# A change to a kernel

A Trainium2 kernel in raw Bass. Each change is traced through the code before it is run; then its result is given, and at the end why.

## The inputs

From the reference program:

~~~python
kernel_name = 'mk_recurrent_d2_jaxref_r8_963ed3'
~~~

The reference program's inputs, by name, type and shape:

~~~text
L0_attn_x: float32 [4, 1024, 128]
L0_attn_qkv_w: float32 [3072, 128]
L0_attn_out_w: float32 [128, 1024]
L0_attn_bias_p: float32 [16, 1, 1]
L0_attn_bias_a: float32 [16, 1, 1]
L0_attn_rope_freqs: float32 [32]
L0_ffn_attn_nw: float32 [128]
L0_ffn_attn_nb: float32 [128]
L0_ffn_wg: float32 [128, 8]
L0_ffn_inter_w: float32 [8, 128, 512]
L0_ffn_inter_b: float32 [8, 512]
L0_ffn_output_w: float32 [8, 512, 128]
L0_ffn_output_b: float32 [8, 128]
L0_ffn_res_inter_w: float32 [128, 512]
L0_ffn_res_inter_b: float32 [512]
L0_ffn_res_output_w: float32 [512, 128]
L0_ffn_res_output_b: float32 [128]
L0_ffn_res_coef: float32 [128, 2]
L1_attn_q_w: float32 [128, 128]
L1_attn_k_w: float32 [128, 128]
L1_attn_v_w: float32 [128, 128]
L1_attn_o_w: float32 [128, 128]
L1_attn_cs_w1: float32 [32, 128]
L1_attn_cs_b1: float32 [32]
L1_attn_cs_w2: float32 [16, 32]
L1_attn_cs_b2: float32 [16]
L1_attn_decay_params: float32 [16, 8]
L1_ffn_gate_W: float32 [8, 128]
L1_ffn_gate_b: float32 [8]
L1_ffn_wi_W: float32 [512, 128]
L1_ffn_wi_b: float32 [512]
L1_ffn_wo_W: float32 [128, 512]
L1_ffn_wo_b: float32 [128]
L1_ffn_lora_A: float32 [8, 4, 128]
L1_ffn_lora_B: float32 [8, 512, 4]
~~~

## The kernel

This version passes the check below. Parts that the changes do not touch are left out, as marked.

~~~python
from contextlib import ExitStack
import math
import concourse.bass as bass
from concourse import mybir
ALU = mybir.AluOpType
ACT = mybir.ActivationFunctionType
AX_X = mybir.AxisListType.X
F32 = mybir.dt.float32
BF16 = mybir.dt.bfloat16
I32 = mybir.dt.int32
U32 = mybir.dt.uint32
P = 128
B, S, D = 4, 1024, 128
NT = B * S // P
BT = S // P
H, DH = 16, 64
G = H // 2
E, F, R = 8, 512, 4
FT = F // P
CAP = B * S // E
# ... lines 21 to 25 left out
DMA = 16
CH = 512
# ... lines 28 to 37 left out
        self.eng, self.sem, self.count = eng, sem, 0
    def link(self, ins):
        self.count += 1
        ins.then_inc(self.sem, 1)
        self.eng.wait_ge(self.sem, self.count)
# ... lines 43 to 46 left out
def row_stats(v, ch, src, st, b, eps, sem_var):
# ... lines 48 to 54 left out
    v.tensor_scalar(st.var[:, n], st.mean_var[:, n, 1], eps, None, ALU.add).then_inc(sem_var, 1)
# ... lines 56 to 66 left out
def prepare(nc, K, io, sb, ps, sem):
    x_in = [sem(f"x_in{b}") for b in range(B)]
    par_in, wg_in, zero_ready, zero_out = sem("par_in"), sem("wg_in"), sem("zero_ready"), sem("zero_out")
    var_ready, norm_ready = sem("var_ready"), sem("norm_ready")
    xn_ready, a_ready, tr_ready, tr_out = sem("xn_ready"), sem("a_ready"), sem("tr_ready"), sem("tr_out")
    ident_ready, logit_ready, max_sub, exp_ready = sem("ident_ready"), sem("logit_ready"), sem("max_sub"), sem("exp_ready")
    hot_ready, pos_ready, tri_ready, iota_ready = sem("hot_ready"), sem("pos_ready"), sem("tri_ready"), sem("iota_ready")
    dve_own, pool_own = sem("prep_dve"), sem("prep_pool")
# ... lines 75 to 80 left out
    lg = sb("logits0", [P, NT, E + 2])
    r1, r2 = sb("route1", [P, NT, E]), sb("route2", [P, NT, E])
    hot = sb("onehot", [P, NT, E])
    io8 = sb("iota8", [P, NT, E])
# ... lines 85 to 92 stand in the diff
    res_in, res_bias_in = sem("res_in"), sem("res_bias_in")
    h_ready, h_out, o_ready, o_out = sem("rh_ready"), sem("rh_out"), sem("ro_ready"), sem("ro_out")
    idx_ready, scat = sem("idx_ready"), sem("scattered")
    tp = [ps(f"prep_t{i}", [P, 2 * CH]) for i in range(2)]
    logit_bank, counts = ps("logit_ps", [P, CH]), ps("count_ps", [P, 2, NT, E])
    lps = logit_bank[:, 0:NT * (E + 2)].rearrange("p (t e) -> p t e", e=E + 2)
    pre, tot = counts[:, 0], counts[:, 1]
    op = [ps(f"res_out_ps{i}", [P, CH // P, D]) for i in range(2)]
# ... lines 101 to 107 stand in the diff
    NW = NT - NV
    vw = [(K.COS, K.SIN)[i // 2][:, i % 2, :].bitcast(BF16).rearrange("p (h a d) -> p h a d", a=2, d=DH) for i in range(4)]
    vb_ready, vb_hi, vb_lo, vb_wr = sem("vb_ready"), sem("vb_hi"), sem("vb_lo"), [sem(f"vb_wr{s}") for s in range(4)]
    vb_ps = [logit_bank[:].rearrange("p (h d) -> p h d", d=DH),
             counts[:].rearrange("p a t e -> p (a t e)").rearrange("p (h d) -> p h d", d=DH)]
# ... lines 113 to 124 left out
    def take_out(act, j):
        act.wait_ge(o_ready, j + 1)
        act.copy(K.G0[:, j * CT:j * CT + CT, :], op[j % 2][:]).then_inc(o_out, 1)
# ... lines 128 to 130 left out
    with nc.Block() as block:
        @block.sync
        def _(sp):
            for b in range(B):
                sp.dma_start(X[:, b * BT:b * BT + BT, :],
                             io["x"][b].rearrange("(t p) d -> p t d", p=P)).then_inc(x_in[b], DMA)
# ... lines 137 to 140 left out
            sp.dma_start(wgc[:, E:E + 2], io["res_coef"]).then_inc(wg_in, DMA)
            sp.dma_start(w1r[:], io["res_inter_w"]).then_inc(res_in, DMA)
# ... lines 143 to 154 stand in the diff
                sp.wait_ge(va_wr[s], DMA * NV // 2)
            sp.wait_ge(scat, DMA * NT)
# ... lines 157 to 159 left out
        def _(g):
            g.memset(K.ident[:], 0.0).then_inc(pool_own, 1)
            g.memset(neg_half[:], -0.5).then_inc(pool_own, 1)
# ... lines 163 to 169 stand in the diff
                            pattern=[[1, P]], channel_multiplier=-1).then_inc(tri_ready, 1)
            g.memset(one_row[:], 1.0).then_inc(tri_ready, 1)
            g.iota(io8[:], pattern=[[0, NT], [1, E]], base=0, channel_multiplier=0,
                   allow_small_or_imprecise_dtypes=True).then_inc(iota_ready, 1)
            def v_low(t):
                for c in range(2):
                    g.wait_ge(va_hi, 2 * t + c + 1)
                    g.tensor_tensor(vt[t % 2][:, v_heads(c), 1, :], v32[c], vt[t % 2][:, v_heads(c), 0, :],
                                    ALU.subtract).then_inc(va_lo, 1)
            def power(b):
                g.wait_ge(var_ready, b + 1)
                g.tensor_tensor(rstds[:, b].rearrange("p m t -> p (m t)"), spread[:, b].rearrange("p m t -> p (m t)"),
                                neg_half[:], ALU.pow).then_inc(pool_own, 1)
                g.wait_ge(pool_own, b + 4)
                g.tensor_tensor(shift[:, b], back[:, b], rstds[:, b, 0], ALU.mult).then_inc(norm_ready, 1)
# ... lines 185 to 189 left out
            power(3)
            for t in range(2, NV):
# ... lines 192 to 198 stand in the diff
                                     oob_is_err=False).then_inc(scat, DMA)
        @block.vector
        def _(v):
            ch = Chain(v, dve_own)
            def stats(b):
                n = slice(b * BT, b * BT + BT)
                v.wait_ge(x_in[b], DMA)
# ... lines 206 to 216 left out
                v.tensor_scalar(spread[:, b, 1], spread[:, b, 1], 1e-12, None, ALU.add).then_inc(var_ready, 1)
            def affine(b):
# ... lines 219 to 221 left out
                v.wait_ge(xn_ready, b + 1)
# ... lines 223 to 226 left out
                v.tensor_tensor(A[:, n, :], A[:, n, :], mid_axis(bbc[:], BT), ALU.add).then_inc(a_ready, 1)
# ... lines 228 to 444 left out
    sp.dma_start(K.w2[s][:], io["output_w"][e].rearrange("(i p) d -> p i d", p=P)).then_inc(K.w_in[s], DMA)
def load_rows(sp, K, e):
# ... lines 447 to 453 stand in the diff
    pos, ang, tn = sb("pos", [P, S]), sb("ang", [P, S]), sb("turns", [P, S])
    half_pi, one_col = sb("half_pi", [P, 1]), sb("one_col", [P, 1])
    sign = sb("rope_sign", [P, 1])
    dist = sb("dist", [H, FLEN])
    bp, ba = sb("bias_p", [H, 1]), sb("bias_a", [H, 1])
    COS, SIN = K.COS, K.SIN
# ... lines 460 to 466 stand in the diff
    dT = [sb(f"dispatched_t{i}", [P, CAP]) for i in range(2)]
    hT = [sb(f"hidden_t{i}", [P, FT, CAP]) for i in range(2)]
    hp = [ps(f"hid_ps{i}", [P, CH]) for i in range(4)]
    op = [ps(f"out_ps{i}", [P, CAP // P, D]) for i in range(2)]
    tp = [ps(f"dt_ps{i}", [P, CH]) for i in range(2)]
    CT = CAP // P
    TABLE_JOB = E - 3
    w1, w2, dx = K.w1, K.w2, K.dx
    with nc.Block() as block:
        @block.sync
        def _(sp):
            sp.dma_start(b1[:], io["inter_b"]).then_inc(bias_in, DMA)
            sp.dma_start(b2[:], io["output_b"].rearrange("e d -> (e d)").partition_broadcast(P)).then_inc(bias_in, DMA)
            sp.dma_start(b2r[:], io["res_output_b"].partition_broadcast(P)).then_inc(bias_in, DMA)
            for i in range(P // (DH // 2)):
# ... lines 482 to 487 stand in the diff
                sp.wait_ge(o_out, e + 1)
                sp.dma_start(K.eout[bass.ts(e, CAP), :].rearrange("(c p) d -> p c d", p=P), eo[e % 2][:]).then_inc(e_wr[e % 2], DMA)
# ... lines 490 to 497 left out
        def _(g):
            g.iota(pos[:], pattern=[[1, S]], base=0, channel_multiplier=0,
                   allow_small_or_imprecise_dtypes=True).then_inc(pos_made, 1)
            g.iota(dist[:], pattern=[[1, FLEN]], base=-(S - 1), channel_multiplier=0,
                   allow_small_or_imprecise_dtypes=True).then_inc(pos_made, 1)
            g.memset(half_pi[:], math.pi / 2).then_inc(pos_made, 1)
            g.memset(one_col[:], 1.0).then_inc(pos_made, 1)
            g.memset(sign[:], 1.0).then_inc(pos_made, 1)
# ... lines 506 to 511 stand in the diff
                pe.wait_ge(K.d_in[e % RING], DMA * (e // RING + 1))
                if e >= 2:
                    pe.wait_ge(dt_out, e - 1)
                for c in range(CT):
                    mm = pe.transpose(tp[e % 2][:, c * P:c * P + P], dx[e % RING][:, c, :], K.ident[:])
# ... lines 517 to 545 left out
        def _(act):
            act.wait_ge(bias_in, 3 * DMA)
            for e in range(E):
                for i in range(FT):
                    act.wait_ge(h_ready, FT * e + i + 1)
                    if e >= 2 and i == 0:
                        act.wait_ge(o_ready, e - 1)
# ... lines 553 to 558 stand in the diff
                        act.activation(COS[:, k, :], tn[:, ::step], ACT.Sin, bias=half_pi[:, 0:1], scale=-1.0).then_inc(sin_out, 1)
                    act.wait_ge(ln_arg, 1)
                    act.activation(dist[:], dist[:], ACT.Ln, bias=one_col[0:H, 0:1], scale=ba[:, 0:1]).then_inc(ln_out, 1)
        @block.vector
        def _(v):
            ch = Chain(v, own)
# ... lines 565 to 574 left out
            def angles():
                v.wait_ge(pos_made, 7)
                v.wait_ge(fr_in, 4 * DMA)
# ... lines 578 to 586 left out
            def distances():
                v.wait_ge(bp_in, 2 * DMA)
# ... lines 589 to 592 left out
            def tables():
                v.wait_ge(ln_out, 1)
                v.tensor_scalar(dist[:], dist[:], bp[:, 0:1], None, ALU.mult).then_inc(f_ready, 1)
# ... lines 596 to 601 left out
            for e in range(E):
# ... lines 603 to 611 left out
                if e >= 2:
                    v.wait_ge(e_wr[s], DMA * (e // 2))
                v.tensor_tensor(eo[s][:], op[s][:], mid_axis(b2[:, e * D:e * D + D], CT), ALU.add).then_inc(o_out, 1)
                if e == TABLE_JOB + 1:
# ... lines 616 to 623 stand in the diff
    rq = [sb(f"rotated{i}", [P, 2, CH]) for i in range(4)]
    parts = [sb(f"qk_parts{i}", [P, 4, CH], BF16) for i in range(4)]
    pp = [ps(f"proj_ps{i}", [P, 4, CH]) for i in range(2)]
    NC = S // CH
    XNT = K.XNT
# ... lines 629 to 632 left out
    NJ = B * NC
# ... lines 634 to 642 left out
    def rope(v, gi, j):
# ... lines 644 to 646 left out
        v.wait_ge(qk_ready, gi * NJ + (j + 1))
        v.tensor_tensor(q4[:, :, 1, :], q4[:, :, 1, :], SIN[:, :, cs], ALU.mult).then_inc(turned, 1)
        v.tensor_tensor(t1[s][:], q4[:, :, 0, :], COS[:, :, cs], ALU.mult).then_inc(turned, 1)
        v.wait_ge(lo_ready, gi * NJ + max(j, 1))
        v.wait_ge(turned, gi * (2 * NJ) + 2 * (j + 1))
        v.tensor_tensor(rq[r][:], q4[:, :, 1, :], t1[s][:], ALU.add).then_inc(pair, 1)
    def hi_part(act, gi, j):
        s = j % 4
        act.wait_ge(pair, gi * NJ + (j + 3))
        act.wait_ge(qk_wr[s], gi * (DMA * NJ // 4) + (DMA * (j // 4) + 1))
        act.copy(parts[s][:, 0::2, :], rq[s][:]).then_inc(hi_ready, 1)
    def lo_part(g, gi, j):
        s = j % 4
        g.wait_ge(hi_ready, gi * NJ + (j + 1))
        g.tensor_tensor(parts[s][:, 1::2, :], rq[s][:], parts[s][:, 0::2, :], ALU.subtract).then_inc(lo_ready, 1)
    def write(act, gi, j):
        b, c, s = j // NC, j % NC, j % 4
        act.wait_ge(lo_ready, gi * NJ + (j + 2 + LEAD))
        act.dma_start(K.qkscr[bass.ds(gi + b * G, 1), :, :, c * CH:c * CH + CH].rearrange("o p k c -> (o p) k c"),
                      parts[s][:]).then_inc(qk_wr[s], DMA)
    with nc.Block() as block:
        @block.sync
        def _(sp):
            with sp.Fori(0, G // 2 - 1) as gh:
                for r in range(2):
                    sp.wait_ge(qk_ready, gh * (2 * NJ) + (r + 1) * NJ)
                    sp.dma_start(wqk[r][:], io["wqk"][bass.ds(gh * 2 + (r + 2), 1)].rearrange("o p k m -> (o p) k m")).then_inc(wqk_in[r], DMA)
            for s in range(4):
                sp.wait_ge(qk_wr[s], DMA * NJ // 4 + 1)
# ... lines 676 to 679 left out
        def _(g):
            def gather(t):
                g.indirect_dma_start(out=K.MOE[:, t, :], out_offset=None, in_=K.eout,
                                     in_offset=bass.IndirectOffsetOnAxis(K.gather_idx[:, t:t + 1], 0),
                                     bounds_check=E * CAP - 1, oob_is_err=False).then_inc(gath, DMA)
            def mix(b):
                n = slice(b * BT, b * BT + BT)
                g.tensor_tensor(K.MOE[:, n, :], K.MOE[:, n, :], last_axis(K.coef_moe[:, n], D), ALU.mult).then_inc(mixed, 1)
            def mix_in(b):
                n = slice(b * BT, b * BT + BT)
                g.wait_ge(mixed, b + 1)
                g.tensor_tensor(K.G0[:, n, :], K.G0[:, n, :], K.MOE[:, n, :], ALU.add).then_inc(mix_ready, 1)
            for gi in range(G):
                for j, b, c in jobs():
                    lo_part(g, gi, j)
                    n = gi * NJ + j
# ... lines 696 to 706 stand in the diff
        @block.vector
        def _(v):
            for _ in range(2):
                v.nop().then_inc(pair, 1)
            v.nop().then_inc(lo_ready, LEAD + 1)
            with v.Fori(0, G) as gi:
# ... lines 713 to 715 left out
        def _(act):
            for s in range(4):
                act.nop().then_inc(qk_wr[s], 1)
            def step(gi, u, there):
                if there(u + LEAD):
# ... lines 721 to 731 stand in the diff
                for r in range(2):
                    pe.wait_ge(wqk_in[r], gh * DMA + DMA)
                    for j, b, c in jobs():
                        s = j % 2
                        pe.wait_ge(pair, gh * (2 * NJ) + (r * NJ + j + 1))
                        x, lo = XNT[:, b * S:b * S + S], c * CH
# ... lines 738 to 741 left out
def load_scores_in(sp, K, ix, s):
    q = K.qkscr[bass.ds(ix % B * G + ix // B, 1)].rearrange("o p k c -> (o p) k c")
    rows = slice(s * DH, s * DH + DH)
    sp.dma_start(K.QS[s][0:DH, :], q[rows, 0, :]).then_inc(K.qk_in[s], DMA)
    sp.dma_start(K.QS[s][DH:P, :], q[rows, 1, :]).then_inc(K.qk_in[s], DMA)
    sp.dma_start(K.KS[s][0:DH, :], q[rows, 2, :]).then_inc(K.qk_in[s], DMA)
    sp.dma_start(K.KS[s][DH:P, :], q[rows, 2, :]).then_inc(K.qk_in[s], DMA)
    sp.dma_start(K.KL[s][0:DH, :], q[rows, 3, :]).then_inc(K.qk_in[s], DMA)
    sp.dma_start(K.KL[s][DH:P, :], q[rows, 3, :]).then_inc(K.qk_in[s], DMA)
def load_table(sp, K, g, s):
    tab = bass.AP(tensor=K.fscr.tensor, offset=(g * 2 + s) * FLEN, ap=[[1, P], [1, TAB]])
# ... lines 753 to 780 stand in the diff
    sp_ = [ps(f"score_ps{i}", [P, S]) for i in range(2)]
# ... lines 782 to 791 left out
    NI = B * G
    U = 2 * BT
    LV = 2
    LS, LE, LT = LV + 11, LV + 10, LV + 9
# ... lines 796 to 806 left out
    with nc.Block() as block:
        @block.sync
        def _(sp):
            def load_v(ix, s):
# ... lines 811 to 813 left out
                sp.dma_start(VV[s][:], v).then_inc(v_in[s], DMA)
            def lo_turn(it, n):
                r = n % U
                sp.wait_ge(low_made, at(it, U, n + 1))
                if n % BT == 0 and not (isinstance(it, int) and it == 0):
                    sp.wait_ge(pv_ready, at(it, 2, n // BT - 1))
                sp.sem_inc(add_begun, 1)
                sp.dma_start(LO[:, r, :, :], LQ[n % NL][:], transpose=True).then_inc(lo_in[n % NL], DMA)
            def units(g, b, last=False):
                it = g * B + b
                for n in range(U):
                    lo_turn(it, n)
                    s = n // BT
                    if n % BT == 2 and not (isinstance(it, int) and it == 0):
                        sp.wait_ge(op_ready, at(it, 4, 2 * (s + 1) - 4))
                        load_v(it, s)
                    if n in (BT, U - 1) and not (last and b == B - 1):
                        s = n // (U - 1)
                        sp.wait_ge(s_ready, at(it, U, BT * (s + 1)))
                        sp.wait_ge(biased, at(it, U, BT * (s + 1)))
                        load_scores_in(sp, K, it + 1, s)
                        if b == B - 1:
# ... lines 836 to 842 stand in the diff
                for b in range(B):
# ... lines 844 to 849 stand in the diff
                s, t, k = n // BT % 2, n % BT, n // U
                if t == 0:
                    pe.wait_ge(qk_in[s], at(it, 6 * DMA, 6 * DMA * (k + 1)))
                if not (isinstance(it, int) and it == 0 and n < 2):
                    pe.wait_ge(biased, at(it, U, n - 1))
                o, q = sp_[n % 2], slice(t * P, t * P + P)
# ... lines 856 to 859 left out
                mm.then_inc(s_ready, 1)
            def turn(it, n):
                pe.wait_ge(exped, at(it, U, n + 1))
# ... lines 863 to 867 left out
            def by_v(it, hh, j):
                h = hh % 2
                if j == 0:
                    pe.wait_ge(v_in[h], at(it, DMA, DMA * (hh // 2 + 1)))
                    copied(pe, it, BT * hh + BT - 2)
                    copied(pe, it, BT * hh + BT - 1)
                if j == HI_STEPS:
                    for i in range(NL):
                        pe.wait_ge(lo_in[i], at(it, DMA * U // NL, DMA * BT // NL * (hh + 1)))
# ... lines 877 to 879 left out
                for k in range(j % 2 * 4, j % 2 * 4 + 4):
# ... lines 881 to 884 left out
                    else:
                        for c in range(2):
                            r = BT * h + 4 * c
                            mm = pe.matmul(ov[c][c * DH:c * DH + DH], VV[h][:, k, 0:DH], LO[:, r:r + 4, k, :],
                                           start=False, stop=(k == BT - 1), skip_group_check=True)
                if j == V_STEPS - 1:
# ... lines 891 to 897 stand in the diff
                    for k in range(4):
                        q = slice(k * P, k * P + P)
# ... lines 900 to 902 left out
                    mm.then_inc(op_ready, 1)
            def step(it, u, there):
                n = u + LV
                if there(u + LS):
                    scores(it, u + LS)
                if there(u + LT):
                    turn(it, u + LT)
                if there(n) and n % BT == PROJ_STEP:
# ... lines 911 to 917 stand in the diff
            def bias_max(it, n):
                s, t = n // BT % 2, n % BT
                v.wait_ge(s_ready, at(it, U, n + 1))
                if t == 0:
                    v.wait_ge(tab_in[s], (it + n // U) // B * DMA + DMA)
                if not (isinstance(it, int) and it == 0 and n < 2):
                    v.wait_ge(exped, at(it, U, n - 1))
                j = t * P
                v.memset(gate[:, n % 2:n % 2 + 1], 0.0)
                v.tensor_tensor_reduce(SB[n % 2][:], sp_[n % 2][:], TB[s][:, j:j + S], -1.0, 3.0e38,
                                       ALU.add, ALU.min, neg_max[:, n % 16:n % 16 + 1]).then_inc(biased, 1)
            def invert(it, hh):
                h = hh % 2
# ... lines 931 to 941 stand in the diff
                v.wait_ge(turned, at(it, U, n + 1))
                v.tensor_copy(PT[:, n % U, :, :], tp[n % 2][:]).then_inc(hi_dve, 1)
            def take_out(it, hh):
                v.wait_ge(pv_ready, at(it, 2, hh + 1))
                v.tensor_copy(OH[1][:], ov[1][:].rearrange("p t q -> p (t q)")).then_inc(ot_hi[1], 1)
                for c in range(2):
                    v.wait_ge(ot_hi[c], at(it, 2, hh + 1))
                    v.tensor_tensor(OL[c][:], ov[c][:].rearrange("p t q -> p (t q)"), OH[c][:],
                                    ALU.subtract).then_inc(ot_ready[c], 1)
            def scale_share(it, hh):
                h = hh % 2
                v.wait_ge(recip, at(it, 2, hh + 1))
                for c in range(2):
                    v.wait_ge(op_ready, at(it, 4, 2 * hh + c + 1))
                    v.wait_ge(added, at(it, 4, 2 * hh + c + 1))
                    v.tensor_tensor(SH[c][:], ov[c][:], last_axis(inv[:, BT * h + 4 * c:BT * h + 4 * c + 4], D),
                                    ALU.mult).then_inc(scaled, 1)
# ... lines 959 to 966 stand in the diff
                    bias_max(it, u + LS)
                if there(n) and j == V_STEPS - 1:
                    invert(it, hh)
                if there(n) and j == PROJ_STEP:
# ... lines 971 to 980 stand in the diff
                act.wait_ge(biased, at(it, U, n + 1))
                if not (isinstance(it, int) and it == 0 and n < NP):
                    act.wait_ge(turned, at(it, U, n - NP + 1))
                    act.wait_ge(low_made, at(it, U, n - NP + 1))
# ... lines 985 to 989 left out
            def untile(it, n):
                if n % BT == 0 and not (isinstance(it, int) and it == 0 and n < U):
                    act.wait_ge(pv_ready, at(it, 2, n // BT - 1))
                act.wait_ge(turned, at(it, U, n + 1))
                act.copy(PT[:, n % U, :, :], tp[n % 2][:]).then_inc(hi_act, 1)
            def take_out(it, hh):
                act.wait_ge(pv_ready, at(it, 2, hh + 1))
                act.copy(OH[0][:], ov[0][:].rearrange("p t q -> p (t q)")).then_inc(ot_hi[0], 1)
# ... lines 998 to 1007 left out
        def _(g):
            def low(it, n):
                g.wait_ge(exped, at(it, U, n + 1))
                if not (isinstance(it, int) and it == 0 and n < NL):
                    g.wait_ge(lo_in[n % NL], at(it, DMA * U // NL, DMA * (n // NL)))
                g.tensor_tensor(LQ[n % NL][:], PR[n % NP][:], PRB[n % NP], ALU.subtract).then_inc(low_made, 1)
            def add_share(it, h, c):
# ... lines 1015 to 1017 left out
                acc = K.SACC[:, row:row + 4, :] if isinstance(row, int) else K.SACC[:, bass.ds(row, 4), :]
                g.tensor_tensor(acc, acc, SH[c][:], ALU.add).then_inc(added, 1)
            def step(it, u, there):
                if there(u + LT):
                    low(it, u + LT)
# ... lines 1023 to 1044 stand in the diff
    io8, r1, hot, col = sb("iota8_1", [P, NT, E]), sb("route1_1", [P, NT, E]), sb("onehot1", [P, NT, E]), sb("cols1", [P, 2, NT])
    wz_in, iota_ready = sem("wz_in"), sem("iota1_ready")
# ... lines 1047 to 1060 left out
    X, XN, X1, XNT = K.X, K.XN, K.X, K.XNT
# ... lines 1062 to 1069 left out
        out = [(0, i) for i in range(FIRST, NA)] if b == 0 and f == 0 else []
        return out + ([(b + 1, i) for i in range(*AT[f])] if b + 1 < B else [])
# ... lines 1072 to 1087 stand in the diff
            sp.dma_start(gb[:], io["gate_b"].partition_broadcast(P)).then_inc(wz_in, DMA)
            for dst, src in ((lbf[0:ER, :], io["lora_b"]), (lbf[ER:2 * ER, :], io["lora_b"]), (lbf[2 * ER:3 * ER, :], io["lora_b"]),
# ... lines 1090 to 1093 left out
            sp.wait_ge(K.fin_in, 7 * DMA)
        @block.vector
# ... lines 1096 to 1103 stand in the diff
                v.nop().then_inc(xn_ready, 1)
            lg = ZL[:, :, 0:E]
            def best_gate():
# ... lines 1107 to 1110 left out
                v.tensor_tensor(lg, lg, last_axis(col[:, 0, :], E), ALU.subtract).then_inc(max_sub, 1)
# ... lines 1112 to 1129 left out
            def scan(b, f):
# ... lines 1131 to 1136 left out
                v.tensor_tensor(pj[n % 2][:], pj[n % 2][:], KT[:, b % 2, :], ALU.mult).then_inc(kv_ready, 1)
                v.wait_ge(kv_ready, n + 1)
# ... lines 1139 to 1148 stand in the diff
            for b in range(B):
                for f in range(FE):
# ... lines 1151 to 1162 left out
        def _(g):
# ... lines 1164 to 1167 left out
            def rstd(b):
                n = slice(b * BT, b * BT + BT)
                g.wait_ge(var_ready, b + 1)
                g.tensor_tensor(st.rstd[:, n], st.var[:, n], neg_half[:, n], ALU.pow).then_inc(rstd_ready, 1)
            def join(b):
# ... lines 1173 to 1185 stand in the diff
                    n = b * FE + f
                    g.wait_ge(scanned, n + 1)
# ... lines 1188 to 1191 left out
                    g.tensor_tensor(WT[:, n % 2, :], SC[:, n % 2, :], QT[:, b % 2, :], ALU.mult).then_inc(weighed, 1)
# ... lines 1193 to 1306 left out
def finish(nc, K, io, sb, ps, sem):
    zt_ready, zt_out, h_ready, h_out, o_ready, y_ready = (sem("zt_ready"), sem("zt_out"), sem("fh_ready"),
                                                          sem("fh_out"), sem("fo_ready"), sem("y_ready"))
    g1_ready, mixed, x2_ready, out_wr = sem("g1_ready"), sem("mixed"), sem("x2_ready"), sem("out_wr")
# ... lines 1311 to 1316 left out
    NJ = NT // 4
    with nc.Block() as block:
# ... lines 1319 to 1382 left out
        def _(v):
            low = slice(2 * ER, 3 * ER)
            for j in range(NJ):
                v.wait_ge(z_up, j + 1)
                v.tensor_tensor(ZT[low, j * CH:j * CH + CH], pb[j][low, :], ZT[low, j * CH:j * CH + CH],
                                ALU.subtract).then_inc(zt_out, 1)
            for j in range(NJ):
                s, n = j % 2, slice(4 * j, 4 * j + 4)
                v.wait_ge(o_ready, j + 1)
                if j >= 2:
                    v.wait_ge(mixed, j - 1)
                v.tensor_tensor(Y[s][:], pb[4 + s][:].rearrange("p (t d) -> p t d", d=D), mid_axis(wob[:], 4),
                                ALU.add).then_inc(y_ready, 1)
                v.wait_ge(g1_ready, j + 1)
                v.tensor_tensor(K.S1[:, n, :], K.S1[:, n, :], Y[s][:], ALU.mult).then_inc(mixed, 1)
def program(nc, io):
    with ExitStack() as outer:
        def maker(stack):
            def sb(name, shape, dt=F32):
                return stack.enter_context(nc.sbuf_tensor(name, shape, dt))
# ... lines 1403 to 1405 left out
        def sem(name):
            return outer.enter_context(nc.semaphore(name))
        sb, _ = maker(outer)
        K = Shared()
        K.ident = sb("ident", [P, P])
        K.G0, K.SACC = sb("g0", [P, NT, D]), sb("s0", [P, NT, D])
        K.disp = nc.dram_tensor("dispatch", [E * CAP, D], F32, kind="Internal").ap()
        K.eout = nc.dram_tensor("expert_rows", [E * CAP, D], F32, kind="Internal").ap()
        K.fscr = nc.dram_tensor("bias_by_distance", [H, FLEN], F32, kind="Internal").ap()
        K.vscr = nc.dram_tensor("v_parts", [NT, P, H, 2 * DH], BF16, kind="Internal").ap()
        K.qkscr = nc.dram_tensor("qk_parts", [B * G, P, 4, S], BF16, kind="Internal").ap()
        def run(block):
# ... lines 1418 to 1435 stand in the diff
                with ExitStack() as moe:
                    sb_moe, _ = maker(moe)
                    K.XN, K.coef_res = sb_moe("xn", [P, NT, D]), sb_moe("coef_res", [P, NT])
                    K.w1 = [sb_moe(f"w1_{i}", [P, F]) for i in range(RING)]
                    K.w2 = [sb_moe(f"w2_{i}", [P, FT, D]) for i in range(RING)]
                    K.dx = [sb_moe(f"dispatched{i}", [P, CAP // P, D]) for i in range(RING)]
                    K.w_in, K.d_in = [sem(f"w_in{s}") for s in range(RING)], [sem(f"d_in{s}") for s in range(RING)]
                    run(prepare)
                    run(experts)
# ... lines 1445 to 1451 stand in the diff
        K.ZM, K.fin_in = sb("z_masked", [P, NT, 3 * ER]), sem("fin_in")
        run(recur)
        run(finish)
def layouts(inp):
# ... lines 1456 to 1465 left out
    wo2 = np.concatenate([wo, wo], axis=1)
# ... lines 1467 to 1498 left out
~~~

## The check

Each version is built for the chip and then run in the instruction-level simulator with its race detector on. The run must end, and the outputs must be finite and agree with the reference within bounds. A version can fail by a data race, a semaphore race, a deadlock, NaN or inf, wrong values, a read of memory that it has not written, or a refusal by the build. The simulator fills memory that was never written with NaN and refuses most reads of bytes that still belong to an earlier tile. The race detector takes semaphore waits and drains, with what follows from them, as order. Queue order serves between TensorE's matmuls and transposes, except in the row-tile case below; on another engine it does not order a compute instruction's write after an earlier compute instruction's read, whatever the distance. It also counts as data races, when nothing orders them, two engines on one PSUM bank and 32-partition quadrant, reads included; two matmuls from different row tiles of one tiling mode into one bank and quadrant; and two Pool instructions in which different Q7 cores both read or both write the same 16 partitions, the cores being counted from each operand's start partition. A wait on an engine's compute instruction covers its earlier compute instructions. Most reads of SBUF or PSUM bytes last written under another tensor's name are refused, padding included.

## Change 1, to the kernel above

~~~diff
--- before.py
+++ after.py
@@ -85,8 +85,8 @@
     col = sb("route_cols", [P, 12, NT])
     one_row = sb("one_row", [P, NT])
     scatter_idx = sb("scatter_idx", [P, NT], U32)
-    ZQ = E * CAP * D // P // 4
-    Z = sb("zeros", [P, ZQ])
+    NZQ, Z = 8, K.dx[0][:].rearrange("p c d -> p (c d)")
+    ZQ = E * CAP * D // P // NZQ
     w1r, w2r = sb("w1_res", [P, F]), sb("w2_res", [P, FT, D])
     b1r = sb("b1_res_cols", [P, FT])
     hT = [sb(f"res_hidden_t{i}", [P, FT, CH]) for i in range(2)]
@@ -101,7 +101,8 @@
     CT = CH // P
     NR = NT // CT
     X, XN, A, AT = K.XN, K.XN, K.SACC, sb("a_t", [P, B * S])
-    vt = [sb(f"v_parts_a{i}", [P, H, 2, DH], BF16) for i in range(2)]
+    vt = [sb("v_parts_a", [P, H, 2, DH], BF16)[:],
+          K.eo[:].rearrange("p i c d -> p (i c d)").bitcast(BF16).rearrange("p (h a d) -> p h a d", a=2, d=DH)]
     v32 = [hT[0][:, c, :].rearrange("p (h d) -> p h d", d=DH) for c in range(2)]
     va_ready, va_taken, va_hi, va_lo = sem("va_ready"), sem("va_taken"), sem("va_hi"), sem("va_lo")
     va_wr = [sem(f"va_wr{s}") for s in range(2)]
@@ -143,12 +144,12 @@
             sp.dma_start(w2r[:], io["res_output_w"].rearrange("(i p) d -> p i d", p=P)).then_inc(res_in, DMA)
             sp.dma_start(b1r[:], io["res_inter_b"]).then_inc(res_bias_in, DMA)
             sp.wait_ge(zero_ready, 1)
-            for q in range(4):
-                sp.dma_start(K.disp.rearrange("(p t) d -> p (t d)", p=P)[:, q * ZQ:q * ZQ + ZQ], Z[:]).then_inc(zero_out, DMA)
+            for q in range(NZQ):
+                sp.dma_start(K.disp.rearrange("(p t) d -> p (t d)", p=P)[:, q * ZQ:q * ZQ + ZQ], Z).then_inc(zero_out, DMA)
             for t in range(NV):
                 sp.wait_ge(va_hi, 2 * t + 2)
                 sp.wait_ge(va_lo, 2 * t + 2)
-                sp.dma_start(K.vscr[t], vt[t % 2][:].rearrange("p h a d -> p h (a d)")).then_inc(va_wr[t % 2], DMA)
+                sp.dma_start(K.vscr[t], vt[t % 2].rearrange("p h a d -> p h (a d)")).then_inc(va_wr[t % 2], DMA)
             for e in range(RING):
                 load_expert(sp, K, io, e)
             for s in range(2):
@@ -163,7 +164,7 @@
             g.wait_ge(pool_own, 2)
             g.affine_select(out=K.ident[:], in_=K.ident[:], compare_op=ALU.not_equal, fill=1.0, base=0,
                             pattern=[[-1, P]], channel_multiplier=1).then_inc(ident_ready, 1)
-            g.memset(Z[:], 0.0).then_inc(zero_ready, 1)
+            g.memset(Z, 0.0).then_inc(zero_ready, 1)
             g.memset(ones[:], 1.0).then_inc(pool_own, 1)
             g.wait_ge(pool_own, 3)
             g.affine_select(out=tri[:], in_=ones[:], compare_op=ALU.is_gt, fill=0.0, base=0,
@@ -192,7 +193,7 @@
                 v_low(t)
             g.wait_ge(a_ready, B)
             g.wait_ge(idx_ready, 1)
-            g.wait_ge(zero_out, 4 * DMA)
+            g.wait_ge(zero_out, NZQ * DMA)
             for t in range(NT):
                 g.indirect_dma_start(out=K.disp, out_offset=bass.IndirectOffsetOnAxis(scatter_idx[:, t:t + 1], 0),
                                      in_=A[:, t, :], in_offset=None, bounds_check=E * CAP - 1,
@@ -447,7 +448,8 @@
     s = e % RING
     sp.dma_start(K.dx[s][:], K.disp[bass.ts(e, CAP), :].rearrange("(c p) d -> p c d", p=P)).then_inc(K.d_in[s], DMA)
 def experts(nc, K, io, sb, ps, sem):
-    fr_in, bp_in = sem("fr_in"), sem("bp_in")
+    fr_in, bp_in, wo_in = sem("fr_in"), sem("bp_in"), sem("aw_in")
+    WO = K.COS[:].rearrange("p k s -> p (k s)").rearrange("p (h m) -> p h m", m=P)
     pos_made, sin_arg, sin_out = sem("pos_made"), sem("sin_arg"), sem("sin_out")
     ln_arg, ln_out, f_ready, f_wr = sem("ln_arg"), sem("ln_out"), sem("f_ready"), sem("f_wr")
     freq = sb("freq", [P, 1])
@@ -460,7 +462,7 @@
     bias_in = sem("bias_in")
     dt_ready, dt_out = sem("dt_ready"), sem("dt_out")
     h_ready, h_out, o_ready, o_out = sem("h_ready"), sem("h_out"), sem("o_ready"), sem("o_out")
-    e_wr, eo = K.e_wr, K.eo
+    e_wr, eo = K.e_wr, [K.eo[:, i] for i in range(2)]
     own = sem("exp_dve")
     b1 = sb("b1_cols", [P, E, FT])
     b2, b2r = sb("b2_rows", [P, E * D]), sb("b2_res_rows", [P, D])
@@ -482,6 +484,7 @@
                 sp.dma_start(freq[32 * i:32 * i + 32, :], io["freqs"].rearrange("(p o) -> p o", o=1)).then_inc(fr_in, DMA)
             for r in range(2):
                 sp.dma_start(K.wqk[r][:], io["wqk"][r]).then_inc(K.wqk_in[r], DMA)
+            sp.dma_start(WO, io["wo2"].rearrange("h p m -> p h m")).then_inc(wo_in, DMA)
             sp.dma_start(bp[:], io["bias_p"]).then_inc(bp_in, DMA)
             sp.dma_start(ba[:], io["bias_a"]).then_inc(bp_in, DMA)
             for e in range(E):
@@ -506,6 +509,13 @@
             for h in range(2):
                 g.wait_ge(pos_made, 5 + h)
                 g.memset(sign[h * DH:h * DH + DH // 2, :], -1.0).then_inc(pos_made, 1)
+            g.wait_ge(pos_made, 7)
+            g.memset(K.SACC[:], 0.0)
+            g.tensor_copy(K.ident16[:], K.ident[:])
+            g.wait_ge(wo_in, DMA)
+            g.tensor_copy(K.WB[:, 0, :, :], WO).then_inc(pos_made, 1)
+            g.wait_ge(pos_made, 8)
+            g.tensor_tensor(K.WB[:, 1, :, :], WO, K.WB[:, 0, :, :], ALU.subtract).then_inc(pos_made, 1)
         @block.tensor
         def _(pe):
             def turn(e):
@@ -553,6 +563,7 @@
                     act.activation(hT[e % 2][:, i, :], hp[i][:], ACT.Gelu_apprx_tanh, bias=b1[:, e, i:i + 1]).then_inc(h_out, 1)
                 if e == TABLE_JOB:
                     act.wait_ge(sin_arg, 1)
+                    act.wait_ge(pos_made, 9)
                     for k in range(2):
                         step = 1 - 2 * k
                         act.activation(SIN[:, k, :], ang[:, ::step], ACT.Sin, scale=sign[:, 0:1]).then_inc(sin_out, 1)
@@ -616,8 +627,8 @@
                     tables()
 def project(nc, K, io, sb, ps, sem):
     qk_ready, pair, turned = sem("qk_ready"), sem("pair"), sem("rope_turned")
-    hi_ready, lo_ready, qk_wr = sem("hi_ready"), sem("lo_ready"), [sem(f"qk_wr{s}") for s in range(4)]
-    gath, mixed, mix_ready, g0_ready = sem("gathered"), sem("moe_scaled"), sem("mix_ready"), sem("g0_ready")
+    hi_ready, lo_ready, qk_wr = sem("hi_ready"), sem("lo_ready"), K.qk_wr
+    gath, mixed, mix_ready = sem("gathered"), sem("moe_scaled"), sem("mix_ready")
     COS, SIN = K.COS, K.SIN
     wqk, wqk_in = K.wqk, K.wqk_in
     t1 = [sb(f"rope_cos{i}", [P, 2, CH]) for i in range(2)]
@@ -696,11 +707,11 @@
                     if n == 0:
                         for s in range(2):
                             g.wait_ge(K.e_wr[s], DMA * E // 2)
-                    if n < 3 * NT // 2:
-                        if n % 3 < 2:
-                            gather(n // 3 * 2 + n % 3)
-                    elif n % 2 == 0:
-                        k = (n - 3 * NT // 2) // 2
+                    if n < 5 * NT // 4:
+                        if n % 5 < 4:
+                            gather(n // 5 * 4 + n % 5)
+                    elif n % 2 == 0 and n < 5 * NT // 4 + 4 * B:
+                        k = (n - 5 * NT // 4) // 2
                         if k == 0:
                             g.wait_ge(gath, DMA * NT)
                         (mix, mix_in)[k % 2](k // 2)
@@ -721,11 +732,11 @@
                     hi_part(act, gi, u + LEAD)
                 if there(u):
                     write(act, gi, u)
+                if isinstance(gi, int) and gi == G - 1 and 0 <= u < B:
+                    n = slice(u * BT, u * BT + BT)
+                    act.wait_ge(mix_ready, u + 1)
+                    act.activation(K.G0[:, n, :], K.G0[:, n, :], ACT.Silu)
             run_jobs(act, step)
-            act.wait_ge(mix_ready, B)
-            act.activation(K.G0[:], K.G0[:], ACT.Silu).then_inc(g0_ready, 1)
-            for s in range(4):
-                act.wait_ge(qk_wr[s], G * (DMA * NJ // 4) + 1)
         @block.tensor
         def _(pe):
             with pe.Fori(0, G // 2) as gh:
@@ -753,28 +764,26 @@
     sp.dma_start(K.TB[s][:], tab).then_inc(K.tab_in[s], DMA)
 def attend(nc, K, io, sb, ps, sem):
     qk_in, tab_in = K.qk_in, K.tab_in
-    v_in, wo_in = [sem(f"av_in{s}") for s in range(2)], sem("aw_in")
+    v_in = [sem(f"av_in{s}") for s in range(2)]
     s_ready, biased, exped = sem("s_ready"), sem("biased"), sem("exped")
     turned, hi_act, hi_dve = sem("turned"), sem("hi_by_act"), sem("hi_by_dve")
     low_made, lo_in = sem("low_made"), [sem(f"lo_in{i}") for i in range(4)]
-    pv_ready, ot_ready, op_ready, zeroed = sem("pv_ready"), [sem(f"ot_ready{c}") for c in range(2)], sem("op_ready"), sem("acc_zeroed")
+    pv_ready, ot_ready, op_ready = sem("pv_ready"), [sem(f"ot_ready{c}") for c in range(2)], sem("op_ready")
     scaled, added, add_begun = sem("scaled"), sem("added"), sem("add_begun")
     recip = sem("recip")
+    WB, ident16 = K.WB, K.ident16
     QS, KS, KL, TB = K.QS, K.KS, K.KL, K.TB
     VV = [sb(f"v_hi_lo{s}", [P, BT, 2 * DH], BF16) for s in range(2)]
-    WO = sb("wo_rows", [P, H, P])
     SB = [sb(f"scores{i}", [P, S]) for i in range(2)]
     NP, NL = 4, 4
     PR = [sb(f"probs{i}", [P, S]) for i in range(NP)]
     LQ = [sb(f"probs_lo{i}", [P, S], BF16) for i in range(NL)]
-    ident16 = sb("ident_bf16", [P, P], BF16)
     PT = sb("probs_t_hi", [P, 2 * BT, BT, P], BF16)
     LO = sb("probs_t_lo", [P, 2 * BT, BT, P], BF16)
-    WB = sb("wo_parts", [P, 2, H, P], BF16)
     OH = [sb(f"out_t_hi{i}", [P, CH], BF16) for i in range(2)]
     OL = [sb(f"out_t_lo{i}", [P, CH], BF16) for i in range(2)]
     SH = [sb(f"share{i}", [P, 4, D]) for i in range(2)]
-    ot_hi, wo_ready = [sem(f"ot_hi{c}") for c in range(2)], sem("wo_ready")
+    ot_hi = [sem(f"ot_hi{c}") for c in range(2)]
     neg_max, row_sum = sb("neg_max", [P, 16]), sb("row_sum", [P, 16])
     inv = sb("inv_sum", [P, 16])
     gate = sb("wait_holder", [P, 2])
@@ -836,7 +845,8 @@
                             load_table(sp, K, g + 1, s)
             for s in range(2):
                 load_v(0, s)
-            sp.dma_start(WO[:], io["wo2"].rearrange("h p m -> p h m")).then_inc(wo_in, DMA)
+            for s in range(4):
+                sp.wait_ge(K.qk_wr[s], G * (DMA * S * B // CH // 4) + 1)
             for b in range(B):
                 units(0, b)
             with sp.Fori(1, G - 1) as g:
@@ -844,6 +854,10 @@
                     units(g, b)
             for b in range(B):
                 units(G - 1, b, last=True)
+            sp.wait_ge(s_ready, NI * U)
+            for b in range(B):
+                sp.dma_start(K.X[:, b * BT:b * BT + BT, :],
+                             io["x"][b].rearrange("(t p) d -> p t d", p=P)).then_inc(K.x_in[min(b, 1)], DMA)
         @block.tensor
         def _(pe):
             def scores(it, n):
@@ -891,7 +905,6 @@
                     mm.then_inc(pv_ready, 1)
             def out(it, hh):
                 w = it // B * 2 + hh % 2
-                pe.wait_ge(wo_ready, 2)
                 w_hi, w_lo = [WB[:, i, bass.ds(w, 1), :].rearrange("p o m -> p (o m)") for i in range(2)]
                 for c in range(2):
                     pe.wait_ge(ot_ready[c], at(it, 2, hh + 1))
@@ -911,7 +924,6 @@
                     out(it, n // BT)
                 if there(n) and n % BT < V_STEPS:
                     by_v(it, n // BT, n % BT)
-            pe.wait_ge(zeroed, 2)
             run(pe, step)
         @block.vector
         def _(v):
@@ -931,11 +943,6 @@
                 v.wait_ge(exped, at(it, U, BT * (hh + 1)))
                 v.wait_ge(scaled, at(it, 4, 2 * hh + 2))
                 v.reciprocal(inv[:, BT * h:BT * h + BT], row_sum[:, BT * h:BT * h + BT]).then_inc(recip, 1)
-            def split_wo():
-                v.wait_ge(wo_in, DMA)
-                v.tensor_copy(WB[:, 0, :, :], WO[:]).then_inc(wo_ready, 1)
-                v.wait_ge(wo_ready, 1)
-                v.tensor_tensor(WB[:, 1, :, :], WO[:], WB[:, 0, :, :], ALU.subtract).then_inc(wo_ready, 1)
             def untile(it, n):
                 if n % BT == 1 and not (isinstance(it, int) and it == 0 and n < U):
                     v.wait_ge(pv_ready, at(it, 2, n // BT - 1))
@@ -959,8 +966,6 @@
             def step(it, u, there):
                 n = u + LV
                 hh, j = n // BT, n % BT
-                if isinstance(it, int) and it == 0 and u == 4 - LS:
-                    split_wo()
                 if there(n) and j == OUT_STEP:
                     take_out(it, hh)
                 if there(u + LS):
@@ -971,10 +976,13 @@
                     scale_share(it, hh)
                 if there(u + LT) and by_dve(u + LT):
                     untile(it, u + LT)
-            v.memset(K.SACC[:], 0.0).then_inc(zeroed, 1)
-            v.tensor_copy(ident16[:], K.ident[:]).then_inc(zeroed, 1)
             v.nop().then_inc(scaled, 2)
             run(v, step)
+            first, temp = slice(0, BT), SB[0][:].rearrange("p (t d) -> p t d", d=D)
+            v.wait_ge(K.x_in[0], DMA)
+            v.tensor_tensor(temp, K.SACC[:, first, :], K.G0[:, first, :], ALU.mult).then_inc(K.joined, 1)
+            v.wait_ge(K.joined, 1)
+            v.tensor_tensor(K.X[:, first, :], K.X[:, first, :], temp, ALU.add).then_inc(K.joined, 1)
         @block.scalar
         def _(act):
             def exp(it, n):
@@ -1023,22 +1031,21 @@
                 for c in range(2):
                     if there(u) and u % BT == BT - 2 + c:
                         add_share(it, u // BT, c)
-            g.wait_ge(zeroed, 1)
             g.nop().then_inc(added, 2)
             run(g, step)
 def recur(nc, K, io, sb, ps, sem):
-    x_in = [sem("x_again_in"), sem("x_rest_in")]
+    x_in = K.x_in
     vo_in = sem("vo_in")
     w_in, base_ready = sem("rw_in"), sem("base_ready")
     var_ready, rstd_ready, half_ready = sem("var1_ready"), sem("rstd1_ready"), sem("half1_ready")
     xn_ready, made, kv_ready = sem("xn1_ready"), sem("made"), sem("kv_ready")
     scanned, weighed, weighed_used, s1_ready, s1_out = (sem("scanned"), sem("weighed"), sem("weighed_used"),
                                                         sem("s1_ready"), sem("s1_out"))
-    own, pool_own, joined = sem("recur_dve"), sem("recur_pool"), sem("joined")
+    own, pool_own, joined = sem("recur_dve"), sem("recur_pool"), K.joined
     aux_made, aux_out, lam_raw = sem("aux_made"), sem("aux_out"), sem("lam_raw")
     st = NormStats(sb, "ln1")
     neg_half = sb("neg_half1", [P, NT])
-    prod = [sb(f"s0_g0_{i}", [P, BT, D]) for i in range(2)]
+    prod = sb("s0_g0", [P, BT, D])
     lbf = sb("lora_b_f32", [3 * ER, F])
     wz, gb = sb("gate_lora_a", [P, NZ]), sb("gate_b", [P, E])
     ZL = sb("z_rows", [P, NT, NZ])
@@ -1072,16 +1079,10 @@
     with nc.Block() as block:
         @block.sync
         def _(sp):
-            def load_x(b):
-                sp.dma_start(X[:, b * BT:b * BT + BT, :],
-                             io["x"][b].rearrange("(t p) d -> p t d", p=P)).then_inc(x_in[min(b, 1)], DMA)
-            load_x(0)
             for dst, src in ((wq[:], io["q_w"]), (wk[:], io["k_w"]), (c1w[:], io["cs_w1"]),
                              (c2w[:], io["cs_w2"]), (c1b[:], io["cs_b1"]), (c2b[:], io["cs_b2"])):
                 sp.dma_start(dst, src).then_inc(w_in, DMA)
             sp.dma_start(base[:], io["decay"]).then_inc(w_in, DMA)
-            for b in range(1, B):
-                load_x(b)
             sp.dma_start(wv[:], io["v_w"]).then_inc(vo_in, DMA)
             sp.dma_start(wo[:], io["o_w"]).then_inc(vo_in, DMA)
             sp.dma_start(wz[:], io["wz"]).then_inc(wz_in, DMA)
@@ -1096,8 +1097,7 @@
         def _(v):
             ch = Chain(v, own)
             def stats(b):
-                if b >= 1:
-                    v.wait_ge(joined, b)
+                v.wait_ge(joined, b + 2)
                 row_stats(v, ch, X1, st, b, 1e-5, var_ready)
             def norm(b):
                 apply_norm(v, ch, X1, XN, st, b, rstd_ready, b + 1)
@@ -1139,10 +1139,6 @@
                 if n >= 2:
                     v.wait_ge(weighed, n - 1)
                 v.tensor_tensor_scan(SC[:, n % 2, :], lam, pj[n % 2][:], 0.0, ALU.mult, ALU.add).then_inc(scanned, 1)
-            v.wait_ge(x_in[0], DMA)
-            first = slice(0, BT)
-            ch.link(v.tensor_tensor(prod[0][:], K.SACC[:, first, :], K.G0[:, first, :], ALU.mult))
-            ch.link(v.tensor_tensor(X1[:, first, :], X[:, first, :], prod[0][:], ALU.add))
             for b in range(2):
                 stats(b)
                 norm(b)
@@ -1173,13 +1169,15 @@
                 n = slice(b * BT, b * BT + BT)
                 g.wait_ge(x_in[1], (B - 1) * DMA)
                 if b >= 2:
-                    g.wait_ge(joined, b - 1)
-                g.tensor_tensor(prod[1][:], K.SACC[:, n, :], K.G0[:, n, :], ALU.mult).then_inc(pool_own, 1)
+                    g.wait_ge(joined, b + 1)
+                g.tensor_tensor(prod[:], K.SACC[:, n, :], K.G0[:, n, :], ALU.mult).then_inc(pool_own, 1)
                 g.wait_ge(pool_own, b)
-                g.tensor_tensor(X1[:, n, :], X[:, n, :], prod[1][:], ALU.add).then_inc(joined, 1)
+                g.tensor_tensor(X1[:, n, :], X[:, n, :], prod[:], ALU.add).then_inc(joined, 1)
             rstd(0)
+            g.wait_ge(xn_ready, 1)
             join(1)
             rstd(1)
+            g.wait_ge(xn_ready, 2)
             join(2)
             for b in range(B):
                 for f in range(FE):
@@ -1418,18 +1416,21 @@
             with ExitStack() as own:
                 block_sb, block_ps = maker(own)
                 block(nc, K, io, block_sb, block_ps, sem)
+        K.X = sb("x1", [P, NT, D])
+        K.x_in, K.joined = [sem("x_again_in"), sem("x_rest_in")], sem("joined")
+        K.qk_wr = [sem(f"qk_wr{s}") for s in range(4)]
         K.qk_in, K.tab_in = [[sem(f"{n}_in{s}") for s in range(2)] for n in ("aqk", "at")]
         with ExitStack() as heads:
             sb_in, _ = maker(heads)
-            K.QS = [sb_in(f"q_hi_lo{s}", [P, S], BF16) for s in range(2)]
-            K.KS = [sb_in(f"k_hi_hi{s}", [P, S], BF16) for s in range(2)]
-            K.KL = [sb_in(f"k_lo_lo{s}", [P, S], BF16) for s in range(2)]
+            home = [K.X[:, 4 * i:4 * i + 4, :].rearrange("p t d -> p (t d)").bitcast(BF16) for i in range(6)]
+            K.QS, K.KS, K.KL = [home[2 * i:2 * i + 2] for i in range(3)]
             K.TB = [sb_in(f"bias_tab{s}", [P, TAB]) for s in range(2)]
+            K.WB, K.ident16 = sb_in("wo_parts", [P, 2, H, P], BF16), sb_in("ident_bf16", [P, P], BF16)
             with ExitStack() as layer0:
                 sb0, _ = maker(layer0)
                 K.XNT = sb0("xn_t", [P, B * S])
                 K.wv, K.wv_in = sb0("wv", [P, H * DH]), sem("wv_in")
-                K.eo, K.e_wr = [sb0(f"expert_out{i}", [P, CAP // P, D]) for i in range(2)], [sem("e_wr0"), sem("e_wr1")]
+                K.eo, K.e_wr = sb0("expert_out", [P, 2, CAP // P, D]), [sem("e_wr0"), sem("e_wr1")]
                 K.wqk, K.wqk_in = [sb0(f"wqk{i}", [P, 4, P]) for i in range(2)], [sem(f"wqk_in{i}") for i in range(2)]
                 K.COS, K.SIN = sb0("cos_tables", [P, 2, S]), sb0("sin_tables", [P, 2, S])
                 K.coef_moe, K.gather_idx = sb0("coef_moe", [P, NT]), sb0("gather_idx", [P, NT], U32)
@@ -1445,7 +1446,6 @@
                 K.MOE = sb0("moe_rows", [P, NT, D])
                 run(project)
             run(attend)
-        K.X = sb("x1", [P, NT, D])
         K.XN, K.XNT, K.S1 = sb("xn1", [P, NT, D]), sb("xn1_t", [P, B * S]), sb("s1", [P, NT, D])
         K.lb, K.wi, K.wo1 = sb("lora_b_parts", [3 * ER, F], BF16), sb("wi", [P, F]), sb("wo_t", [P, FT, D])
         K.wib, K.wob = sb("wi_b", [P, FT]), sb("wo_b", [P, D])
~~~

### Trace

1. Hunks in order.
 - prepare: `Z` becomes a view of `K.dx[0]`, eight zeroing DMAs instead of four; `vt[1]` becomes a bf16 view of `K.eo`, now one tensor.
 - experts: `WO` is a view of `K.COS`, loaded by SP. Pool zeroes `K.SACC`, fills `K.ident16` and `K.WB`, and takes `pos_made` to 9. ACT waits for 9 before the tables.
 - project: `qk_wr` is shared, gathers are denser, Silu is done per batch, and the final `qk_wr` wait is gone.
 - attend: SP takes that `qk_wr` wait, `zeroed`/`wo_ready` and their work go, x is reloaded at the end, and DVE joins batch 0.
 - recur: x loads and the first join go, `joined` counts shift, two `xn_ready` waits appear, `prod` is one buffer.
 - program: `K.X` is allocated early, QS/KS/KL are views of it, and WB/ident16 live in `heads`.

2. Zeros. CAP = 512, so `dx[0]` is [P, 4, 128], or 512 columns. ZQ = 8·512·128/128/8 = 512, and 8·512 = 4096 columns covers `disp`. Can a row load overwrite `dx[0]` while a zeroing DMA reads it? Pool does `g.wait_ge(zero_out, NZQ * DMA)` before the scatters, and SP does `sp.wait_ge(scat, DMA * NT)`, so later row loads are behind all eight DMAs. The memset and the DMA use one tensor name. Closed.

3. `vt[1]`. `K.eo` holds 2·4·128 = 1024 fp32 = 2048 bf16, equal to 16·2·64. The reading DMA is covered by `sp.wait_ge(va_wr[s], DMA * NV // 2)` inside prepare, and experts writes `eo` only in the next block. The lists `[K.eo[:, i] ...]` still accept `eo[s][:]`.

4. `WO` on COS. 2·1024 = 2048 fp32 = 16·128. In prepare `vw[0]` and `vw[1]` also live on COS. Their semaphore `vb_wr` is local to prepare; its final waits are in lines left out. The earlier COS writer in experts needed the same completion, and a local semaphore cannot be awaited in another block. In experts, SP's load raises `wo_in`; Pool waits for 16, copies WB[0] (`pos_made` 8), waits for 8, and subtracts (9).
 Count: two iotas, two column memsets and `sign` give 5, the two half-sign memsets give 6 and 7. ACT's `act.wait_ge(pos_made, 9)` precedes both Sin writes, so COS is overwritten only after both Pool reads. All increments come from Pool, and DVE's wait for 7 remains valid. Pool depends only on an early SP DMA, so no cycle forms.

5. Pool operands. WB, ident16 and SACC are SBUF, so Pool may use them. The subtract with mixed fp32 and bf16 is the same form as `lo_part`. The memset and the ident16 copy carry no increment; do they finish before anything waits? The wait on 9 at ACT covers Pool's earlier instructions under the stated check, and the block ends before attend. SACC was `A` in prepare; its scatter reads ended at `scat`. No printed line of experts or project reads SACC, though some lines there are left out.

6. Gather and mix. NJ = 4·2 = 8, G·NJ = 64. For n < 40 with n%5 < 4 the index is n//5·4 + n%5: n = 0 gives 0, n = 3 gives 3, n = 5 gives 4, n = 38 gives 31; 32 tiles once each. Then n = 40, 42, …, 54 gives k = 0…7: mix(0), mix_in(0), …, mix_in(3). The first waits `gath` 512, all 32 gathers. `mix_ready` reaches 4 at n = 54, inside gi = 6.

7. Silu at gi = 7, u = 0…3 waits `mix_ready` u+1. Pool reaches n = 54 with the `hi_ready` counts that ACT supplied before this, so no cycle arises. Each activation touches exactly batch u, finished by mix_in(u). Does the last pass have an integer gi? `run_jobs` is left out; the guard form matches `isinstance(it, int)` elsewhere and a peeled pipeline tail. No printed line contradicts it.

8. The moved `qk_wr` wait. The constant is 8·(16·1024·4/512/4)+1 = 8·32+1 = 257, equal to the removed `G * (DMA * NJ // 4) + 1`. The danger is SBUF: `parts` is released while its DMAs may still read it. What lies there in attend? From the end of `heads`, in KiB: XNT 0–16, wv to 20, eo to 24, wqk to 28, COS/SIN to 44, two columns to 44.25, MOE to 60.25, t1 to 68.25, rq to 84.25, parts to 100.25. Attend: VV 0–4, SB to 12, PR to 28, LQ to 36, PT to 68, LO to 100, OH to 102. So `parts` meets LO and the start of OH[0].
 LO is written only by SP's transposes, which SP issues after the four waits. OH is written after `pv_ready`, whose low-half matmuls wait `lo_in`, which follows those transposes. `load_v` before the wait touches 0–4 only. The DRAM reads of `qkscr` for the next heads also follow the wait. Closed.

9. QS/KS/KL in `K.X`. Four tiles are 512 fp32 = 1024 bf16 = S, and six homes use 24 of 32 tiles. Nothing printed uses `K.X` before. All accesses carry the name `x1`.
 Reload: `sp.wait_ge(s_ready, NI * U)` is 512, one per scores group, so every PE read of the homes has finished. Earlier loads were awaited by PE through `qk_in`. The reload cannot race.

10. DVE's batch 0 join. Are SACC tiles 0–7 final? Batch 0 ends at it = 28. The last `scale_share` waits `added` ≥ 31·4+4 = 128; minus the two nop counts this is 126 real additions, so only the last two, of it = 31, may be open. Closed. Can `SB[0]` still be read by ACT? The last `invert` waits `exped` for 512, so all exponentials have finished. X waits `x_in[0]`; the second operation waits `joined` 1 and brings it to 2.

11. recur counts. stats(0) needs 2, already there. join(1) brings 3, stats(1) needs 3. join(2) waits 3 and gives 4; join(3) waits 4 and gives 5; stats(3) needs 5. Pool waits `x_in[1]` 48 for the other three loads. Could the new waits on `xn_ready` lock? norm(0) needs only rstd(0), issued before the wait for 1; stats(1) then follows join(1); norm(1) needs rstd(1), issued before the wait for 2. The printed `v.nop().then_inc(xn_ready, 1)` stands just ahead of `lg` and ends a norm, so neither wait blocks. `prod` is only Pool's, as `prod[1]` was.

12. Removed waits. `zeroed` and `wo_ready` protected SACC, ident16 and WB, all now produced two blocks earlier. Space: experts and project grow by 12.25 KiB (X 16 + WB and ident16 8.25 − old Q/K 12); prepare by 4.25 after Z and one `vt` go. RING and several tensors are left out, so no total can be formed; project's printed tensors come to roughly 170 KiB plus small ones. Attend and recur shrink.

13. Weighing. No certain fault was found. The riskiest new accesses are attend's writes over the released `parts`, closed by SP's 257 wait before `units`, and the x reload over QS/KS/KL, closed by the `s_ready` wait for 512. What remains open is the hidden `run_jobs` and the space in experts. The forecast is a pass.

Verdict before the run: it passes the check (chance of passing: 81 in 100).

### Result

The version passed the check. It also gave the right result on a Trainium2 chip.

## Why change 1 passed

A near version failed with a data race:

~~~text
RaceCondition: Serialization hazard (Pool instruction with Q7 core 0 writing SBUF partitions 64-79 then Pool instruction with Q7 core 4 writing SBUF partitions 64-79): the earlier instruction is Pool instruction #76 and engine Pool is only synchronized with Pool instructions through #75 when the current instruction issues; two Q7 cores both reading, or both writing, the same 16 SBUF partitions at the same time can corrupt data and hang the Pool engine (seen on trn2 hardware). Make the Pool engine wait for the earlier instruction's completion before it issues the current one.
Earlier instruction:
[cut]
~~~

From that version to this one:

~~~diff
--- before.py
+++ after.py
@@ -510,4 +510,5 @@
                 g.wait_ge(pos_made, 5 + h)
                 g.memset(sign[h * DH:h * DH + DH // 2, :], -1.0).then_inc(pos_made, 1)
+            g.wait_ge(pos_made, 7)
             g.memset(K.SACC[:], 0.0)
             g.tensor_copy(K.ident16[:], K.ident[:])
~~~

The near version broke in Pool's new work in `experts`. The last sign memset, at h = 1, writes `sign[h * DH:h * DH + DH // 2, :]`, partitions 64 to 95. Counted from start partition 64, Q7 core 0 writes 64–79. `g.memset(K.SACC[:], 0.0)` starts at 0, so core 4 writes 64–79. The Trainium skill's GPSIMD page says consecutive Pool instructions are no barrier between cores; the check counts two cores writing the same 16 partitions as a race.

`g.wait_ge(pos_made, 7)` closes it: two iotas and three memsets give 5, h = 0 gives 6, h = 1 gives 7, so the SACC memset issues only after the h = 1 memset completes. The copies and subtract after it work from partition 0, so the core map stays the same.

The near version lacks only that line. Its message names core 0, then core 4, on 64–79, with Pool synchronized through #75. The part shown names no tensors, but the only printed Pool instruction of `experts` that starts at partition 64 is the h = 1 memset, and its own wait for 6 covers Pool's instructions only through the h = 0 memset. In the kernel before the change, the printed Pool code of `experts` shows no full-width instruction after the sign memsets.

The trace in hindsight. The forecast was right. Steps 8 and 9 closed real risks: 257 for the stored parts, 512 for the reload over the Q and K homes. Step 4 counted `pos_made` to 7 for the sign memsets but did not ask which Q7 cores write which partitions, and step 5 checked only memory, the subtract's form and completion; the wait for 7 that decides the case was never named. Steps 4, 7 and 12 rested on left-out lines (`vb_wr` waits, `run_jobs`, space), and step 8's offsets on a guess at placement. The pass settles these for this run: `run_jobs` and the space hold.

To carry over. When full-width Pool work is added after a Pool instruction that starts at another partition, map the Q7 cores from each operand's start and check for a wait on the earlier instruction's completion between the two.
